# A change to a kernel

A Trainium2 kernel in Tile for eight cores. Each change is traced through the code before it is run; then its result is given, and at the end why.

## The inputs

From the reference program:

~~~python
kernel_name = 'mk_decoder_postln_d1_seqx_r4_1db7b8'
~~~

The reference program's inputs, by name, type and shape, before any split over the cores:

~~~text
x: bfloat16 [8, 512, 256]
ctx_1024: bfloat16 [8, 512, 256]
L0_attn_Wq: bfloat16 [256, 256]
L0_attn_Wkv: bfloat16 [256, 512]
L0_attn_q_g: bfloat16 [16]
L0_attn_q_b: bfloat16 [16]
L0_attn_k_g: bfloat16 [16]
L0_attn_k_b: bfloat16 [16]
L0_attn_Wwin: bfloat16 [256, 32]
L0_attn_bwin: bfloat16 [32]
L0_attn_Wout: bfloat16 [256, 256]
L0_ffn_router_w: bfloat16 [8, 256]
L0_ffn_expert_w1: bfloat16 [8, 1024, 256]
L0_ffn_expert_w2: bfloat16 [8, 256, 1024]
~~~

## The kernel

This version passes the check below.

~~~python
import concourse.bass as bass
import concourse.tile as tile
from concourse import mybir
from concourse.libnrt import PhysicalAddress, get_dma_mask_from_physical, logical_to_physical_core_id
F32 = mybir.dt.float32
BF = mybir.dt.bfloat16
AF = mybir.ActivationFunctionType
OP = mybir.AluOpType
AX = mybir.AxisListType
CORES = ("core_a", "core_b", "hbm")
NW = 17
KB = 48
EPS = 1e-5
def input_shard_spec():
    return {"x": (CORES, None, None), "ctx_1024": (CORES, None, None)}
def kernel(tc, ins, outs):
    nc = tc.nc
    ins = {k: (v[:] if len(v.shape) == 1 else v[:, :] if len(v.shape) == 2 else v[:, :, :]) for k, v in ins.items()}
    x = ins["x"].flatten_outer_dims()
    ctx = ins["ctx_1024"].flatten_outer_dims()
    out = outs[0][:, :, :]
    V, S, G, T, SY = nc.vector, nc.scalar, nc.gpsimd, nc.tensor, nc.sync
    with tc.sbuf_pool(name="cst", bufs=1) as C, \
         tc.sbuf_pool(name="wk", bufs=2) as W, \
         tc.psum_pool(name="ps", bufs=1) as PS, \
         tc.tile_pool(name="dr", bufs=1, space=bass.MemoryType.DRAM) as DR:
        class Banks:
            def __init__(self, banks):
                self.use(banks)
            def use(self, banks):
                self.banks, self.n = banks, 0
            def __call__(self, dt=F32):
                b = self.banks[self.n % len(self.banks)]
                self.n += 1
                return PS.tile([128, 512] if dt == F32 else [128, 1024], dt, tag=f"b{b}", name=f"b{b}")
        ps = Banks(list(range(8)))
        class Pinned:
            def __init__(self, engine):
                self.engine = engine
            def __getattr__(self, name):
                call = getattr(self.engine, name)
                def pinned(*a, **k):
                    r = call(*a, **k)
                    return tc.keep_in_program_order(r) if isinstance(r, bass.BassInstruction) else r
                return pinned
        V, S, T, SY = Pinned(nc.vector), Pinned(nc.scalar), Pinned(nc.tensor), Pinned(nc.sync)
        xT = C.tile([128, 2, 512], BF, name="xT")
        SY.dma_start(out=xT[:], in_=x[:, :], transpose=True)
        wkv = C.tile([128, 2, 512], BF, name="wkv")
        nc.scalar.dma_start(out=wkv[:], in_=ins["L0_attn_Wkv"].rearrange("(k p) n -> p k n", p=128))
        wwin = C.tile([128, 2, 32], BF, name="wwin")
        nc.scalar.dma_start(out=wwin[:], in_=ins["L0_attn_Wwin"].rearrange("(k p) n -> p k n", p=128))
        bwin = C.tile([1, 32], BF, name="bwin")
        nc.scalar.dma_start(out=bwin[:], in_=ins["L0_attn_bwin"].unsqueeze(0))
        wq = C.tile([128, 2, 256], BF, name="wq")
        SY.dma_start(out=wq[:], in_=ins["L0_attn_Wq"].rearrange("(k p) n -> p k n", p=128))
        gb4 = C.tile([16, 4], BF, name="gb4")
        with nc.allow_non_contiguous_dma(reason="four 16-vectors"):
            for i, nm in enumerate(["k_g", "k_b", "q_g", "q_b"]):
                SY.dma_start(out=gb4[:, i:i + 1], in_=ins["L0_attn_" + nm].unsqueeze(1))
        ident = C.tile([128, 128], BF, name="ident")
        V.memset(ident[:], 1.0)
        G.affine_select(ident[:], ident[:], pattern=[[-1, 128]], compare_op=OP.is_equal, fill=0.0, base=0, channel_multiplier=1)
        every = C.tile([128, 8, 4, 256], BF, name="every")
        flat = every[:].rearrange("p r t n -> p (r t n)")
        vr = flat[:, 0:2176].rearrange("p (b n) -> p b n", b=16)
        z = flat[:, 2176:3328].bitcast(F32).rearrange("p (t w h) -> p t w h", t=4, w=9)
        neg = flat[:, 3328:4096]
        lnc = flat[:, 4096:5120].bitcast(F32)
        rsc = flat[:, 5120:5632]
        ones = C.tile([128, 128], BF, name="ones")
        V.memset(ones[:], 1.0)
        busy = Banks([7])()
        for _ in range(32):
            T.matmul(busy[:, 0:128], ones[:], ones[:], start=True, stop=True)
        V.memset(neg, -1e9)
        bm = C.tile([128, 8, 16], BF, name="bm")
        V.memset(bm[:], 1.0 / 16)
        G.affine_select(bm[:], bm[:], pattern=[[-16, 8], [0, 16]], compare_op=OP.is_ge, fill=0.0, base=0, channel_multiplier=1)
        G.affine_select(bm[:], bm[:], pattern=[[16, 8], [0, 16]], compare_op=OP.is_ge, fill=0.0, base=15, channel_multiplier=-1)
        bmf = bm[:].rearrange("p a b -> p (a b)")
        cm = C.tile([128, 128], BF, name="cm")
        V.tensor_sub(cm[:], ident[:], bmf)
        epsc = C.tile([128, 1], F32, name="epsc")
        V.memset(epsc[:], EPS)
        nhalf = C.tile([128, 1], F32, name="nhalf")
        V.memset(nhalf[:], -0.5)
        rr = C.tile([128, 9], F32, name="rr")
        G.iota(rr[:], pattern=[[1, 9]], base=0, channel_multiplier=0, allow_small_or_imprecise_dtypes=True)
        bmc = C.tile([128, 32], BF, name="bmc")
        V.memset(bmc[:], 0.0)
        V.tensor_copy(bmc[:, 0:8], bm[:, :, 0])
        ex = C.tile([128, 4, 128], BF, name="ex")
        for n in range(4):
            V.tensor_copy(ex[:, n].rearrange("p (a b) -> p a b", a=8), ident[:, 32 * n:32 * n + 8].unsqueeze(2).broadcast_to([128, 8, 16]))
        hm = C.tile([128, 4], F32, name="hm")
        V.tensor_add(hm[:], bm[:, 0:4, 0], bm[:, 4:8, 0])
        V.tensor_scalar(hm[:], hm[:], 16.0, None, OP.mult)
        rep = C.tile([16, 8, 16], BF, name="rep")
        V.tensor_copy(rep[:], ident[0:16, 0:16].unsqueeze(1).broadcast_to([16, 8, 16]))
        zr = C.tile([8, 16, 17], BF, name="zr")
        V.memset(zr[:], 0.0)
        V.memset(zr[:, :, 16], 1.0)
        km = C.tile([128, 2, 4, 528], BF, name="km")
        V.memset(km[:, :, :, 0:8], 0.0)
        V.memset(km[:, :, :, 520:528], 0.0)
        vs = C.tile([128, 4, 2, 8, 17], BF, name="vs")
        V.memset(vs[:, :, :, :, 16], 1.0)
        eb = C.tile([128, 4, 16, 64], BF, name="eb")
        (G.memset(eb[:].rearrange("p a b c -> p (a b c)").bitcast(F32), 0.0))
        tiny = C.tile([128, 1], F32, name="tiny")
        S.activation(tiny[:], ones[:, 0:1], AF.Silu)
        pd = DR.tile([512, KB * 16], BF, name="pd")
        vd = DR.tile([528, 272], BF, name="vd")
        for t in range(4):
            S.dma_start(out=pd[t * 128:(t + 1) * 128, :], in_=neg)
        SY.dma_start(out=vd[0:8, :], in_=zr[:].rearrange("p h d -> p (h d)"))
        SY.dma_start(out=vd[520:528, :], in_=zr[:].rearrange("p h d -> p (h d)"))
        ctxT = C.tile([128, 2, 512], BF, name="ctxT")
        SY.dma_start(out=ctxT[:], in_=ctx[:, :], transpose=True)
        xtok = C.tile([128, 4, 256], BF, name="xtok")
        SY.dma_start(out=xtok[:], in_=x.rearrange("(t p) n -> p t n", p=128))
        ctok = C.tile([128, 4, 256], BF, name="ctok")
        SY.dma_start(out=ctok[:], in_=ctx.rearrange("(t p) n -> p t n", p=128))
        wout = C.tile([128, 2, 256], BF, name="wout")
        SY.dma_start(out=wout[:], in_=ins["L0_attn_Wout"].rearrange("(k p) n -> p k n", p=128))
        rw8 = C.tile([8, 256], BF, name="rw8")
        SY.dma_start(out=rw8[:], in_=ins["L0_ffn_router_w"])
        qn = C.tile([128, 2, 512], BF, name="qn")
        hbuf = C.tile([128, 2, 8, 256], BF, name="hbuf")
        hb2 = hbuf[:].rearrange("p a b c -> p a (b c)")
        cen, tm = [hb2[:, i].rearrange("p (n s) -> p n s", n=4) for i in range(2)]
        sqs = {}
        def project(i, c):
            wt = (wkv, wq)[i]
            p = ps()
            for k in range(2):
                T.matmul(p[:], wt[:, k, c * 128: (c + 1) * 128], xT[:, k, :], start=(k == 0), stop=(k == 1))
            s_ = W.tile([128, 512], BF, tag="silu", name="silu", bufs=4)
            S.activation(s_[:], p[:], AF.Silu)
            return s_
        def center(n, s_):
            pc = ps()
            T.matmul(pc[:], cm[:], s_[:], start=True, stop=True)
            if n < 2:
                V.tensor_copy(cen[:, n], pc[:])
            else:
                S.activation(cen[:, n], pc[:], AF.Copy)
            sq = W.tile([128, 512], BF, tag="sq", name="sq", bufs=4)
            V.tensor_tensor(sq[:], cen[:, n], cen[:, n], OP.mult)
            sqs[n] = sq
        sk = [project(0, c) for c in range(2)]
        pw = ps()
        for t in range(4):
            for k in range(2):
                T.matmul(pw[:, t * 32:(t + 1) * 32], xT[:, k, t * 128:(t + 1) * 128], wwin[:, k, :], start=(k == 0), stop=False)
            T.matmul(pw[:, t * 32:(t + 1) * 32], ones[0:1, :], bwin[:], start=False, stop=True)
        wp = C.tile([128, 4, 32], F32, name="wp")
        S.activation(wp[:], pw[:, 0:128].rearrange("p (t n) -> p t n", t=4), AF.Silu)
        sq_ = [project(1, c) for c in range(2)]
        th = C.tile([128, 4, 32], F32, name="th")
        S.activation(th[:], wp[:], AF.Tanh, scale=0.5)
        center(0, sk[0])
        wid = C.tile([128, 4, 16], F32, name="wid")
        V.tensor_scalar(wid[:], th[:, :, 0:16], 4.0, 4.5, OP.mult, OP.add)
        shp = C.tile([128, 4, 16], F32, name="shp")
        V.tensor_scalar(shp[:], th[:, :, 16:32], 4.75, 5.25, OP.mult, OP.add)
        pen = C.tile([128, 4, NW, 16], BF, name="pen")
        pb = C.tile([128, 4, KB, 16], BF, name="pb")
        def slopes(t):
            zt = z[:, t:t + 2]
            V.tensor_tensor(zt, wid[:, t:t + 2].unsqueeze(2).broadcast_to([128, 2, 9, 16]),
                            rr[:].unsqueeze(1).unsqueeze(3).broadcast_to([128, 2, 9, 16]), OP.subtract)
            V.tensor_tensor(zt, zt, shp[:, t:t + 2].unsqueeze(2).broadcast_to([128, 2, 9, 16]), OP.mult)
        def penalties(t):
            V.tensor_scalar(pen[:, t:t + 2, 8:17], z[:, t:t + 2], -1.0, 5000.0, OP.add, OP.mult)
            V.tensor_copy(pen[:, t:t + 2, 0:8], pen[:, t:t + 2, 16:8:-1])
            for u in (t, t + 1):
                dst = bass.AP(pd.tensor, pd.offset + u * 128 * KB * 16, [[32 * KB * 16, 4], [(KB + 1) * 16, 32], [1, NW * 16]])
                SY.dma_start(out=dst, in_=pen[:, u].rearrange("p w h -> p (w h)"))
        def band(t):
            SY.dma_start(out=pb[:, t:t + 2].rearrange("p t k h -> p t (k h)"), in_=pd[t * 128:(t + 2) * 128, :].rearrange("(t p) n -> p t n", p=128))
        slopes(0)
        center(1, sk[1])
        center(2, sq_[0])
        S.activation(z[:, 0:2], z[:, 0:2], AF.Tanh, scale=0.5)
        center(3, sq_[1])
        penalties(0)
        slopes(2)
        for t in range(0, 4, 2):
            p = ps()
            for j in range(2):
                for k in range(2):
                    T.matmul(p[:, j * 256:(j + 1) * 256], xT[:, k, (t + j) * 128:(t + j + 1) * 128], wkv[:, k, 256:512], start=(k == 0), stop=(k == 1))
            for j in range(2):
                S.activation(vs[:, t + j, :, :, 0:16].rearrange("p i j d -> p j i d"),
                             p[:, j * 256:(j + 1) * 256].rearrange("p (j i d) -> p j i d", j=8, i=2), AF.Silu)
        SY.dma_start(out=vd[8:520, :].rearrange("(t p) n -> p t n", p=128), in_=vs[:].rearrange("p t i j d -> p t (i j d)"))
        band(0)
        for i in range(2):
            vsrc = bass.AP(vd.tensor, vd.offset + 136 * i, [[272, KB], [32 * 272, 16], [1, 136]])
            SY.dma_start(out=vr[64 * i:64 * i + KB], in_=vsrc)
        gbf = C.tile([128, 4], F32, name="gbf")
        pg = ps()
        T.matmul(pg[:, 0:4], rep[:].rearrange("p a b -> p (a b)"), gb4[:], start=True, stop=True)
        V.tensor_scalar(gbf[:, 2:4], pg[:, 2:4], 0.25, None, OP.mult)
        V.tensor_copy(gbf[:, 0:2], pg[:, 0:2])
        bh = C.tile([128, 4], F32, name="bh")
        V.tensor_scalar(bh[:], hm[:], gbf[:, 1:2], None, OP.mult)
        pv = ps()
        for n in range(4):
            T.matmul(pv[32 * n:32 * n + 32, :], bmc[:], sqs[n][:], start=True, stop=True)
        S.activation(lnc, pv[:], AF.Ln, bias=epsc[:])
        def ranged(lo, hi, banks):
            w = hi - lo
            ps = Banks(banks)
            S.activation(rsc[:, lo:hi], lnc[:, lo:hi], AF.Exp, scale=-0.5)
            for c in range(2):
                pr = ps()
                for i in range(2):
                    n = 2 * i + c
                    T.matmul(pr[:, i * w:(i + 1) * w], ex[:, n, :], rsc[:, lo:hi], start=True, stop=True)
                for i in range(2):
                    n = 2 * i + c
                    V.scalar_tensor_tensor(tm[:, n, lo:hi], pr[:, i * w:(i + 1) * w], gbf[:, 2 * i:2 * i + 1], cen[:, n, lo:hi], OP.mult, OP.mult)
                for v in (2, 3, 0, 1):
                    if v == 2 or (v == 1 and lo == 0):
                        S.activation(km[:, c, v, 8 + lo:8 + hi], tm[:, c, lo:hi], AF.Identity, bias=bh[:, v:v + 1], scale=hm[:, v:v + 1])
                    else:
                        (G if v == 3 else V).tensor_scalar(km[:, c, v, 8 + lo:8 + hi], tm[:, c, lo:hi], gbf[:, 1:2], hm[:, v:v + 1], OP.add, OP.mult)
                V.tensor_scalar(qn[:, c, lo:hi], tm[:, 2 + c, lo:hi], gbf[:, 3:4], None, OP.add)
        ranged(0, 144, [5, 6])
        S.activation(z[:, 2:4], z[:, 2:4], AF.Tanh, scale=0.5)
        penalties(2)
        band(2)
        V, S, T, SY = nc.vector, nc.scalar, nc.tensor, nc.sync
        w1T = C.tile([128, 8, 2, 1024], BF, name="w1T")
        w2T = C.tile([128, 8, 8, 256], BF, name="w2T")
        for e in range(8):
            for dst, nm in ((w1T, "w1"), (w2T, "w2")):
                d = SY.dma_start(out=dst[:, e], in_=ins["L0_ffn_expert_" + nm][e], transpose=True)
                tc.keep_in_program_order(d)
        cneg = C.tile([128, 128], BF, name="cneg")
        G.memset(cneg[:], 0.0)
        G.affine_select(cneg[:], cneg[:], pattern=[[-1, 128]], compare_op=OP.is_ge, fill=-1e10, base=0, channel_multiplier=1)
        rw = C.tile([128, 2, 8], F32, name="rw")
        rwm = C.tile([8, 1], F32, name="rwm")
        V.tensor_reduce(rwm[:], rw8[:], AX.X, OP.add)
        V.tensor_scalar(rwm[:], rwm[:], 1.0 / 256, None, OP.mult)
        rwc = C.tile([8, 256], F32, name="rwc")
        V.tensor_scalar(rwc[:], rw8[:], rwm[:], None, OP.subtract)
        identf = C.tile([128, 128], F32, name="identf")
        G.tensor_copy(identf[:], ident[:])
        prw = ps()
        for k in range(2):
            T.transpose(prw[:, k * 8:(k + 1) * 8], rwc[:, k * 128:(k + 1) * 128], identf[0:8, 0:8])
        V.tensor_copy(rw[:], prw[:, 0:16].rearrange("p (k e) -> p k e", k=2))
        mean = C.tile([128, 128], BF, name="mean")
        G.memset(mean[:], 1.0 / 256)
        pm = ps()
        for k in range(2):
            T.matmul(pm[:], mean[:], ctxT[:, k, :], start=(k == 0), stop=(k == 1))
        for k in range(2):
            V.tensor_tensor(ctxT[:, k], ctxT[:, k], pm[:], OP.subtract)
        tri = C.tile([128, 128], BF, name="tri")
        G.memset(tri[:], 1.0)
        G.affine_select(tri[:], tri[:], pattern=[[1, 128]], compare_op=OP.is_ge, fill=0.0, base=0, channel_multiplier=-1)
        io = C.tile([128, 256], BF, name="io")
        G.iota(io[:], pattern=[[1, 256]], base=1, channel_multiplier=0, allow_small_or_imprecise_dtypes=True)
        tw = C.tile([128, 4, 8, 2], BF, name="tw")
        for j in range(2):
            G.iota(tw[:, j::2, :, 0], pattern=[[0, 2], [0, 8]], base=128 * j + 1, channel_multiplier=1, allow_small_or_imprecise_dtypes=True)
        Mk = C.tile([128, 4, 8], BF, name="Mk")
        x2h = C.tile([128, 4, 256], BF, name="x2h")
        x2l = C.tile([128, 4, 256], BF, name="x2l")
        ybuf = C.tile([128, 2, 2, 256], BF, name="ybuf")
        yT = C.tile([128, 2, 2, 256], BF, name="yT")
        G.memset(yT[:].rearrange("p a b c -> p (a b c)").bitcast(F32), 0.0)
        G.memset(ybuf[:].rearrange("p a b c -> p (a b c)").bitcast(F32), 0.0)
        mine = C.tile([128, 4, 256], BF, name="mine")
        def ln_stats(src):
            st = W.tile([128, 6], F32, tag="bst", name="bst", bufs=4)
            mv = W.tile([128, 2], F32, tag="bmv", name="bmv", bufs=4)
            V.bn_stats(st[:], src)
            V.bn_aggr(mv[:], st[:])
            r = W.tile([128, 1], F32, tag="r2", name="r2", bufs=4)
            V.tensor_scalar(r[:], mv[:, 1:2], EPS, None, OP.add)
            G.tensor_tensor(r[:], r[:], nhalf[:], OP.pow)
            return mv, r
        def norm(dst, src, mv, r, eng=V):
            eng.tensor_scalar(dst, src, mv[:, 0:1], r[:], OP.subtract, OP.mult)
        def transpose2(ps, dst, src, dt=BF):
            p = ps(dt=dt)
            for k in range(2):
                T.transpose(p[:, k * 128:(k + 1) * 128], src[:, k * 128:(k + 1) * 128], (ident if dt == BF else identf)[:])
            S.activation(dst, p[:, 0:256].rearrange("p (k n) -> p k n", k=2), AF.Copy)
        busy = Banks([7])()
        def warm(*srcs):
            for src in srcs:
                T.matmul(busy[:, 0:src.shape[-1]], ident[:], src, start=True, stop=True)
        def attn(t):
            ps = Banks([2 * t, 2 * t + 1] if t < 2 else [4, 5]) if t < 3 else Banks([6, 5])
            E = eb[:, t].rearrange("p (c g j) k -> p g c j k", c=2, g=2)
            pbt = pb[:, t].rearrange("p k (c g j) -> p g c j k", c=2, g=2)
            mx = W.tile([128, 2, 8], BF, tag="mx", name="mx", bufs=4)
            scs = []
            for g in range(2):
                sc = ps()
                scs.append(sc)
                T.matmul(sc[:, 0:384].rearrange("p (c j k) -> p c j k", c=2, j=4), ident[:], pbt[:, g], start=True, stop=True)
                for c in range(2):
                    for b in range(4):
                        o = t * 128 + b * 32
                        T.matmul(sc[b * 32:(b + 1) * 32, c * 192:(c + 1) * 192].rearrange("p (j k) -> p j k", j=4),
                                 qn[64 * g:64 * g + 64, c, o:o + 32], km[64 * g:64 * g + 64, c, :, o:o + KB],
                                 start=False, stop=True, skip_group_check=True)
            for g in range(2):
                s3 = scs[g][:, 0:384].rearrange("p (h k) -> p h k", k=KB)
                V.tensor_reduce(mx[:, g], s3, AX.X, OP.max, negate=True)
                T.matmul(scs[g][:, 0:384], ident[:], mx[:, g].unsqueeze(2).broadcast_to([128, 8, KB]),
                         start=False, stop=True, skip_group_check=True)
                for c in range(2):
                    S.activation(E[:, g, c, :, 0:KB], scs[g][:, c * 192:(c + 1) * 192].rearrange("p (j k) -> p j k", j=4), AF.Exp)
                yield
            E = eb[:, t]
            pt = ps(dt=BF)
            at = W.tile([128, 8, 128], BF, tag="at", name="at", bufs=3)
            for u in range(2):
                for j in range(4 * u, 4 * u + 4):
                    T.transpose(pt[:, j * 128:(j + 1) * 128], E[:, 2 * j:2 * j + 2, :].rearrange("p a k -> p (a k)"), ident[:])
            for u in range(2):
                S.activation(at[:, 4 * u:4 * u + 4], pt[:, u * 512:u * 512 + 512].rearrange("p (j n) -> p j n", j=4), AF.Copy)
            warm(*[E[:, 8 * u:8 * u + 8, :].rearrange("p a k -> p (a k)") for u in range(2)])
            yield
            pos = [ps(), ps()]
            for j in range(8):
                for i in range(2):
                    for b in range(4):
                        T.matmul(pos[i][b * 32:(b + 1) * 32, j * 17:(j + 1) * 17], at[64 * i:64 * i + KB, j, b * 32:(b + 1) * 32],
                                 vr[64 * i:64 * i + KB, 4 * t + b, j * 17:(j + 1) * 17], start=True, stop=True)
            yield
            warm(at[:, 0:4].rearrange("p j n -> p (j n)"))
            ri = W.tile([128, 2, 8], F32, tag="ri", name="ri", bufs=4)
            ob = W.tile([128, 8, 2, 16], BF, tag="ob", name="ob", bufs=4)
            for i in range(2):
                po3 = pos[i][:, 0:136].rearrange("p (h d) -> p h d", d=17)
                V.reciprocal(ri[:, i], po3[:, :, 16])
                V.tensor_tensor(ob[:, :, i], po3[:, :, 0:16], ri[:, i].unsqueeze(2).broadcast_to([128, 8, 16]), OP.mult)
            yield
            oT = W.tile([128, 2, 128], BF, tag="oT", name="oT", bufs=4)
            transpose2(ps, oT[:], ob[:].rearrange("p j i d -> p (j i d)"))
            pz = ps()
            for c in range(2):
                T.matmul(pz[:, 0:256], oT[:, c, :], wout[:, c, :], start=(c == 0), stop=(c == 1))
            yield
            tz = W.tile([128, 256], F32, tag="tz", name="tz", bufs=2)
            S.activation(tz, pz[:, 0:256], AF.Tanh, scale=0.5)
            V.scalar_tensor_tensor(tz, tz, 1.0, pz[:, 0:256], OP.add, OP.mult)
            y1 = W.tile([128, 256], F32, tag="y1", name="y1", bufs=3)
            V.scalar_tensor_tensor(y1[:], tz, 0.5, xtok[:, t, :], OP.mult, OP.add)
            yield
            y1b = W.tile([128, 256], BF, tag="y1b", name="y1b", bufs=4)
            S.activation(y1b[:], y1[:], AF.Copy)
            y1T = W.tile([128, 2, 128], BF, tag="y1T", name="y1T", bufs=4)
            transpose2(ps, y1T[:], y1b[:])
            warm(y1b[:], y1b[:])
            mv, r = ln_stats(y1[:])
            yield
            n = (t + 1) * 128
            pq = ps()
            for k in range(2):
                T.matmul(pq[:, 0:n], y1T[:, k, :], ctxT[:, k, 0:n], start=(k == 0), stop=False)
            T.matmul(pq[:, n - 128:n], ident[:], cneg[:], start=False, stop=True)
            warm(y1T[:].rearrange("p k n -> p (k n)"))
            ss = W.tile([128, 1], F32, tag="ss", name="ss", bufs=4)
            m = W.tile([128, 1], F32, tag="m", name="m", bufs=4)
            V.tensor_reduce(m[:], pq[:, 0:n], AX.X, OP.max, negate=True)
            r16 = W.tile([128, 1], F32, tag="r16", name="r16", bufs=4)
            V.tensor_scalar(r16[:], r[:], 1.0 / 16, None, OP.mult)
            V.tensor_tensor(m[:], m[:], r16[:], OP.mult)
            yield
            P = W.tile([128, 512], BF, tag="P", name="P", bufs=3)
            S.activation(P[:, 0:n], pq[:, 0:n], AF.Exp, bias=m[:], scale=r16[:], accum_out=ss[:])
            x1 = W.tile([128, 256], F32, tag="x1", name="x1", bufs=4)
            nb = W.tile([128, 1], F32, tag="nb", name="nb", bufs=4)
            V.scalar_tensor_tensor(nb[:], mv[:, 0:1], -1.0, r[:], OP.mult, OP.mult)
            S.activation(x1[:], y1[:], AF.Identity, bias=nb[:], scale=r[:])
            yield
            pt = ps(dt=BF)
            for i in range(t + 1):
                T.transpose(pt[:, i * 128:(i + 1) * 128], P[:, i * 128:(i + 1) * 128], ident[:])
            PT = W.tile([128, 512], BF, tag="PT", name="PT", bufs=2)
            S.activation(PT[:, 0:n], pt[:, 0:n], AF.Copy)
            warm(P[:, 0:n])
            passed.add(t)
            if len(passed) == 4:
                S.activation(W.tile([128, 1], BF, tag="gl", name="gl")[:], PT[:, n - 1:n], AF.Gelu)
            pa = ps()
            for i in range(t + 1):
                T.matmul(pa[:, 0:256], PT[:, i * 128:(i + 1) * 128], ctok[:, i, :], start=(i == 0), stop=(i == t))
            yield
            y2 = W.tile([128, 256], F32, tag="y2", name="y2", bufs=2)
            V.reciprocal(ss[:], ss[:])
            V.scalar_tensor_tensor(y2[:], pa[:, 0:256], ss[:], x1[:], OP.mult, OP.add)
            yield
            y2T = W.tile([128, 2, 128], F32, tag="y2T", name="y2T", bufs=2)
            transpose2(ps, y2T[:], y2[:], F32)
            mv, r = ln_stats(y2[:])
            yield
            pr_ = ps()
            for k in range(2):
                T.matmul(pr_[:, 0:8], y2T[:, k, :], rw[:, k, :], start=(k == 0), stop=(k == 1))
            rs_ = W.tile([128, 8], F32, tag="rs_", name="rs_", bufs=4)
            V.tensor_copy(rs_[:], pr_[:, 0:8])
            m8 = W.tile([128, 8], F32, tag="m8", name="m8", bufs=4)
            V.max(m8[:], rs_[:])
            V.tensor_scalar(Mk[:, t], rs_[:], m8[:, 1:2], None, OP.is_ge)
            routed.add(t)
            dd = W.tile([128, 1], F32, tag="dd", name="dd", bufs=4)
            V.tensor_sub(dd[:], m8[:, 1:2], m8[:, 0:1])
            V.tensor_tensor(dd[:], dd[:], r[:], OP.mult)
            x2 = W.tile([128, 256], F32, tag="x2", name="x2", bufs=3)
            if t < 2:
                norm(x2[:], y2[:], mv, r)
            else:
                nb = W.tile([128, 1], F32, tag="nb2", name="nb2", bufs=2)
                V.scalar_tensor_tensor(nb[:], mv[:, 0:1], -1.0, r[:], OP.mult, OP.mult)
                S.activation(x2[:], y2[:], AF.Identity, bias=nb[:], scale=r[:])
            S.activation(x2h[:, t], x2[:], AF.Copy)
            G.tensor_tensor(x2l[:, t], x2[:], x2h[:, t], OP.subtract)
            S.activation(dd[:], dd[:], AF.Tanh, scale=0.5)
            yield
            e1 = W.tile([128, 8], F32, tag="e1", name="e1", bufs=4)
            E = V if t < 2 else G
            E.tensor_scalar(e1[:], rs_[:], m8[:, 0:1], None, OP.is_equal)
            wb = W.tile([128, 1], F32, tag="wb", name="wb", bufs=4)
            E.tensor_scalar(wb[:], dd[:], 0.5, 0.5, OP.mult, OP.add)
            E.tensor_scalar(e1[:], e1[:], dd[:], None, OP.mult)
            if t < 2:
                V.scalar_tensor_tensor(tw[:, t, :, 1], Mk[:, t], wb[:], e1[:], OP.mult, OP.subtract)
            else:
                mw = W.tile([128, 8], F32, tag="mw", name="mw", bufs=2)
                G.tensor_scalar(mw[:], Mk[:, t], wb[:], None, OP.mult)
                G.tensor_tensor(tw[:, t, :, 1], mw[:], e1[:], OP.subtract)
            yield
        I32 = mybir.dt.int32
        ET = mybir.EngineType
        shc = C.tile([1, 4], I32, name="shc")
        for i, c in enumerate((1, 2, 128, 256)):
            G.memset(shc[:, i:i + 1], c)
        eps = Banks([0, 1, 2])
        Rs, pouts, xss, PTs = {}, {}, {}, {}
        opened = []
        def phases(i):
            ps = eps
            h, e = divmod(i, 8)
            rn = T.shape_register(16 * h + e)
            P = W.tile([128, 2, 256], BF, tag="Pe", name="Pe", bufs=3)
            for j in range(2):
                V.tensor_scalar(P[:, j, :], io[:], Rs[h][:, j, e:e + 1], None, OP.is_equal)
            yield
            px = ps()
            for k in range(2):
                for j in range(2):
                    T.matmul(px[:, k * 256:(k + 1) * 256].shape_from_register(rn), x2h[:, 2 * h + j, k * 128:(k + 1) * 128],
                             P[:, j, :].shape_from_register(rn), start=(j == 0), stop=(j == 1))
            pi = ps()
            for c in range(2):
                for j in range(2):
                    T.matmul(pi[:, 2 * c:2 * c + 2], P[:, j, c * 128:(c + 1) * 128], tw[:, 2 * h + j, e, :], start=(j == 0), stop=(j == 1))
            yield
            xs = W.tile([128, 2, 256], BF, tag="xs", name="xs", bufs=3)
            rv = V.shape_register(8 * h + e)
            V.tensor_copy(xs[:].shape_from_register(rv), px[:].rearrange("p (k n) -> p k n", k=2).shape_from_register(rv))
            inf = W.tile([128, 4], F32, tag="inf", name="inf", bufs=3)
            V.tensor_copy(inf[:], pi[:, 0:4])
            xss[i] = xs
            yield
            PT = W.tile([128, 2, 256], BF, tag="PT8", name="PT8", bufs=5)
            for c in range(2):
                (G if c and h and i not in (11, 12) else V).tensor_scalar(PT[:, c], io[:], inf[:, 2 * c:2 * c + 1], inf[:, 2 * c + 1:2 * c + 2], OP.is_equal, OP.mult)
            PTs[i] = PT
        def lists(h):
            t0, ps = 2 * h, eps
            pr = ps()
            for j in range(2):
                T.matmul(pr[0:1, 16:24], ones[:, 0:1], Mk[:, t0 + j], start=(j == 0), stop=(j == 1))
            for j in range(2):
                T.matmul(pr[:, j * 8:(j + 1) * 8], tri[:], Mk[:, t0 + j], start=True, stop=(j == 0))
                if j:
                    T.matmul(pr[:, 8:16], ones[:], Mk[:, t0], start=False, stop=True)
            yield
            cf = W.tile([1, 16], F32, tag="cf", name="cf")
            V.tensor_scalar(cf[:, 8:16], pr[0:1, 16:24], 128.0, 127.0, OP.is_gt, OP.mult)
            ci = W.tile([1, 20], I32, tag="ci", name="ci")
            V.tensor_copy(ci[:, 16:20], shc[:])
            V.tensor_scalar(ci[:, 0:8], pr[0:1, 16:24], 1.0, None, OP.max)
            V.tensor_scalar(ci[:, 8:16], cf[:, 8:16], 1.0, None, OP.add)
            R = W.tile([128, 2, 8], F32, tag="R", name="R", bufs=2)
            V.tensor_tensor(R[:], pr[:, 0:16].rearrange("p (t e) -> p t e", t=2), Mk[:, t0:t0 + 2], OP.mult)
            Rs[h] = R
            if h:
                yield
            else:
                opened.append(phases(0))
                next(opened[0])
            _, cnt = nc.values_load_multi_w_load_instructions(ci[:, :], engines=(ET.PE, ET.Activation, ET.DVE), min_val=1, max_val=256,
                                                              skip_runtime_bounds_check_because="the counts are clamped to 1..256")
            one, two, c128, c256 = cnt[16:20]
            for e in range(0, 8, 4):
                T.move_shape([T.shape_register(16 * h + e + i) for i in range(4)], [[(one, cnt[e + i])] for i in range(4)])
            for e in range(0, 8, 4):
                T.move_shape([T.shape_register(16 * h + 8 + e + i) for i in range(4)], [[(one, cnt[8 + e + i])] for i in range(4)])
            for e in range(0, 8, 4):
                S.move_shape([S.shape_register(16 * h + e + i) for i in range(4)], [[(one, cnt[e + i]), (c256, two)] for i in range(4)])
            for e in range(0, 8, 4):
                S.move_shape([S.shape_register(16 * h + 8 + e + i) for i in range(4)], [[(one, cnt[8 + e + i]), (c128, two)] for i in range(4)])
            yield
            if not h:
                next(opened[0])
            for e in range(0, 8, 4):
                V.move_shape([V.shape_register(8 * h + e + i) for i in range(4)], [[(one, cnt[e + i]), (c256, two)] for i in range(4)])
            yield
        def accumulator(h):
            t0 = 2 * h
            pout = Banks([3 + 4 * h])()
            pouts[h] = pout[:].rearrange("p (t n) -> p t n", t=2)
            for i, part in enumerate((x2h, x2l)):
                tc.keep_in_program_order(T.matmul(pout[:], ident[:], part[:, t0:t0 + 2].rearrange("p t n -> p (t n)"), start=(i == 0), stop=True,
                                                  skip_group_check=i > 0))
        def experts():
            ps = eps
            def start():
                d0, d1 = opened[0], phases(1)
                next(d0)
                next(d1)
                yield
                next(d1)
                while len(passed) < 4:
                    yield
                up(0)
                yield
                for g in (d1, d0, d1):
                    next(g, None)
                yield
            def dispatch(i):
                for _ in phases(i):
                    pass
            def up(i):
                h, e = divmod(i, 8)
                rn, ra, hb, xs = T.shape_register(16 * h + e), S.shape_register(16 * h + e), hbuf[:, e % 2], xss[i]
                for f in range(0, 8, 2):
                    p = ps()
                    for g in range(2):
                        for k in range(2):
                            T.matmul(p[:, g * 256:(g + 1) * 256].shape_from_register(rn), w1T[:, e, k, (f + g) * 128:(f + g + 1) * 128],
                                     xs[:, k, :].shape_from_register(rn), start=(k == 0), stop=(k == 1))
                    S.activation(hb[:, f:f + 2, :].shape_from_register(ra), p[:].rearrange("p (g n) -> p g n", g=2).shape_from_register(ra), AF.Gelu)
            def down(i):
                h, e = divmod(i, 8)
                rn, ra, hb, yt = T.shape_register(16 * h + e), S.shape_register(16 * h + e), hbuf[:, e % 2], yT[:, e % 2]
                py = ps()
                for k in range(2):
                    for f in range(8):
                        T.matmul(py[:, k * 256:(k + 1) * 256].shape_from_register(rn), w2T[:, e, f, k * 128:(k + 1) * 128],
                                 hb[:, f, :].shape_from_register(rn), start=(f == 0), stop=(f == 7))
                S.activation(yt[:].shape_from_register(ra), py[:].rearrange("p (k n) -> p k n", k=2).shape_from_register(ra), AF.Copy)
            def turn(i):
                h, e = divmod(i, 8)
                rt, rc, rv, yt, yb = (T.shape_register(16 * h + 8 + e), S.shape_register(16 * h + 8 + e),
                                      V.shape_register(8 * h + e), yT[:, e % 2], ybuf[:, e % 2])
                pt = ps()
                py = pt[:, 0:128].bitcast(BF)
                for k in range(2):
                    T.transpose(py[:, k * 128:(k + 1) * 128], yt[:, k, 0:128], ident[:])
                p1 = pt[:, 256:512]
                for k in range(2):
                    T.matmul(p1[:, k * 128:(k + 1) * 128].shape_from_register(rt), yt[:, k, 128:256], ident[:].shape_from_register(rt), start=True, stop=True)
                V.tensor_copy(yb[:, 0], py)
                S.activation(yb[:, 1].rearrange("p (k n) -> p k n", k=2).shape_from_register(rc),
                             p1.rearrange("p (k n) -> p k n", k=2).shape_from_register(rc), AF.Copy)
            def combine(i):
                h, e = divmod(i, 8)
                rc, yb, PT = T.shape_register(16 * h + 8 + e), ybuf[:, e % 2], PTs[i]
                for j in range(2):
                    T.matmul(pouts[h][:, j], PT[:, 0, j * 128:(j + 1) * 128], yb[:, 0], start=False, stop=True, skip_group_check=True)
                for j in range(2):
                    for k in range(2):
                        T.matmul(pouts[h][:, j, k * 128:(k + 1) * 128].shape_from_register(rc), PT[:, 1, j * 128:(j + 1) * 128],
                                 yb[:, 1, k * 128:(k + 1) * 128].shape_from_register(rc), start=False, stop=True, skip_group_check=True)
            def finish_(h):
                st = W.tile([128, 2, 6], F32, tag="fst", name="fst", bufs=2)
                mv = W.tile([128, 2, 2], F32, tag="fmv", name="fmv", bufs=2)
                r = W.tile([128, 2], F32, tag="fr", name="fr", bufs=2)
                nb = W.tile([128, 1], F32, tag="fnb", name="fnb", bufs=2)
                for j in range(2):
                    V.bn_stats(st[:, j], pouts[h][:, j])
                for j in range(2):
                    V.bn_aggr(mv[:, j], st[:, j])
                V.tensor_scalar(r[:], mv[:, :, 1], EPS, None, OP.add)
                G.tensor_tensor(r[:], r[:], nhalf[:].broadcast_to([128, 2]), OP.pow)
                yield
                yield
                V.scalar_tensor_tensor(nb[:], mv[:, 1, 0:1], -1.0, r[:, 1:2], OP.mult, OP.mult)
                pin = tc.keep_in_program_order
                pin(S.activation(mine[:, 2 * h + 1, :], pouts[h][:, 1], AF.Identity, bias=nb[:], scale=r[:, 1:2]))
                pin(V.tensor_scalar(mine[:, 2 * h, :], pouts[h][:, 0], mv[:, 0, 0:1], r[:, 0:1], OP.subtract, OP.mult))
                yield
            yield from start()
            pre, end = None, None
            for i in range(16):
                if i == 0:
                    order(False)
                if {2, 3} <= ready and len(ps.banks) == 3:
                    ps.banks = [0, 1, 2, 4, 5, 6]
                if i + 2 < 16:
                    dispatch(i + 2)
                    yield
                if i + 1 < 16:
                    up(i + 1)
                    yield
                if i > 1:
                    if i in (2, 10):
                        accumulator(i // 8)
                    combine(i - 2)
                    yield
                if i:
                    turn(i - 1)
                    yield
                down(i)
                yield
                if pre is None and i >= 2:
                    while not {2, 3} <= ready:
                        yield
                    pre = lists(1)
                    next(pre)
                elif pre is not None:
                    next(pre, None)
                if i == 3:
                    tc.keep_in_program_order(nc.vector.memset(every[0:1, 0, 0, 0:1], 0.0))
                if i == 9:
                    end = finish_(0)
                if end is not None:
                    next(end, None)
            combine(14)
            turn(15)
            yield
            combine(15)
            yield
            yield from finish_(1)
        def run(gens):
            live = list(gens)
            while live:
                for g in list(live):
                    if next(g, "end") == "end":
                        live.remove(g)
        def delayed(g, n):
            for _ in range(n):
                yield
            yield from g
        ready, passed, routed = set(), set(), set()
        def tile_(t):
            yield from attn(t)
            ready.add(t)
        def order(fixed):
            nonlocal V, S, T
            V, S, T = [Pinned(e) if fixed else e for e in (nc.vector, nc.scalar, nc.tensor)]
        def moe():
            while not {0, 1} <= routed:
                yield
            order(True)
            yield from lists(0)
            yield from experts()
        def ranges():
            for i, (lo, hi) in enumerate(((144, 328), (328, 512))):
                ranged(lo, hi, [2 + 2 * i, 3 + 2 * i])
                yield
            G.memset(hbuf[:].rearrange("p a b c -> p (a b c)").bitcast(F32), 0.0)
        run([tile_(0), ranges()] + [delayed(tile_(t), n) for t, n in ((1,1),(2,3),(3,4))] + [moe()])
        CH = [list(range(8))]
        ENG = [mybir.EngineType.SP, mybir.EngineType.Activation, mybir.EngineType.Pool]
        pid = nc.partition_id(engines=ENG)
        with tc.collective(replica_groups=CH, shared_outs=[every[:]], sems=5) as cc:
            for h in range(2):
                inc = [0] * 4
                for arm in tc.SwitchCoreId([mybir.EngineType.Pool], n=128):
                    r = arm.logical % 8
                    dst = logical_to_physical_core_id(arm.logical - r, arm.node_id_4, trn_type="TRN2")
                    mask = get_dma_mask_from_physical(arm.pa.phys, dst)
                    to = PhysicalAddress.from_phys(dst)
                    cc.remote_dma(every[:, r, 2 * h:2 * h + 2], mine[:, 2 * h:2 * h + 2, :], remote_sem=cc.sems[h * (1 + r // 2)],
                                  pid=to.pnc, routing_id=to.rid, dma_engine_mask=mask)
                    inc[r // 2] += bin(mask).count("1") if arm.logical < 8 else 0
                o = out.rearrange("r (t p) n -> p r t n", p=128)
                with tc.If(pid == 0):
                    if h == 0:
                        cc.wait_inc(cc.sems[0], sum(inc), acquire=[every[:, :, 0:2]])
                        for t in range(2):
                            SY.dma_start(out=o[:, :, t], in_=every[:, :, t, :])
                    else:
                        for q in range(4):
                            cc.wait_inc(cc.sems[1 + q], inc[q], acquire=[every[:, 2 * q:2 * q + 2, 2:4]])
                            for t in range(2, 4):
                                (SY, S)[q % 2].dma_start(out=o[:, 2 * q:2 * q + 2, t], in_=every[:, 2 * q:2 * q + 2, t, :])
~~~

## The check

Each version is built for the chip and then run in the instruction-level simulator with its race detector on. The run must end, and the outputs must be finite and agree with the reference within bounds. A version can fail by a data race, a semaphore race, a deadlock, NaN or inf, wrong values, a read of memory that it has not written, or a refusal by the build. The simulator fills memory that was never written with NaN and refuses most reads of bytes that still belong to an earlier tile. Tile gives a tile its slot at its first write; tiles of one tag take their slots in the order in which the code first writes them, while other ready work may be reordered; a deadlock over slots is found when the kernel is built.

## Change 1, to the kernel above

~~~diff
--- before.py
+++ after.py
@@ -442,6 +442,7 @@
                 mw = W.tile([128, 8], F32, tag="mw", name="mw", bufs=2)
                 G.tensor_scalar(mw[:], Mk[:, t], wb[:], None, OP.mult)
                 G.tensor_tensor(tw[:, t, :, 1], mw[:], e1[:], OP.subtract)
+            weighed.add(t)
             yield
         I32 = mybir.dt.int32
         ET = mybir.EngineType
@@ -517,6 +518,8 @@
                 S.move_shape([S.shape_register(16 * h + 8 + e + i) for i in range(4)], [[(one, cnt[8 + e + i]), (c128, two)] for i in range(4)])
             yield
             if not h:
+                while not {0, 1} <= weighed:
+                    yield
                 next(opened[0])
             for e in range(0, 8, 4):
                 V.move_shape([V.shape_register(8 * h + e + i) for i in range(4)], [[(one, cnt[e + i]), (c256, two)] for i in range(4)])
@@ -535,10 +538,10 @@
                 next(d0)
                 next(d1)
                 yield
-                next(d1)
                 while len(passed) < 4:
                     yield
                 up(0)
+                next(d1)
                 yield
                 for g in (d1, d0, d1):
                     next(g, None)
@@ -658,7 +661,7 @@
             for _ in range(n):
                 yield
             yield from g
-        ready, passed, routed = set(), set(), set()
+        ready, passed, routed, weighed = set(), set(), set(), set()
         def tile_(t):
             yield from attn(t)
             ready.add(t)
@@ -676,7 +679,8 @@
                 ranged(lo, hi, [2 + 2 * i, 3 + 2 * i])
                 yield
             G.memset(hbuf[:].rearrange("p a b c -> p (a b c)").bitcast(F32), 0.0)
-        run([tile_(0), ranges()] + [delayed(tile_(t), n) for t, n in ((1,1),(2,3),(3,4))] + [moe()])
+        m = moe()
+        run([tile_(0), ranges(), delayed(tile_(1), 1), m, delayed(tile_(2), 3), m, delayed(tile_(3), 4), m])
         CH = [list(range(8))]
         ENG = [mybir.EngineType.SP, mybir.EngineType.Activation, mybir.EngineType.Pool]
         pid = nc.partition_id(engines=ENG)
~~~

### Trace

1. Hunks in order. (a) `weighed.add(t)` follows the last `tw[:, t, :, 1]` write in `attn`. (b) `lists(0)` gains `while not {0, 1} <= weighed: yield` before `next(opened[0])`. (c) In `start()` the second `next(d1)` moves behind `up(0)`; this touches tags b0, b1, b2. (d) `weighed` becomes a set. (e) The generator `m` is placed three times in the run list, after tiles 1, 2 and 3. No shape, semaphore or pool size is altered.

2. Does one generator listed three times break `run`? `list(live)` is a copy. When `m` ends, `live.remove(g)` drops one entry; each remaining entry gets "end" from the exhausted generator and drops another. Three removals follow, and nothing calls `m` from inside itself. The name `weighed` is bound before `run` starts any generator.

3. Rounds by hand. `attn` has 15 steps: two scores, then 11 = `passed`, 14 = `routed`, 15 = `weighed`. Tile 1 is at step k in round k+1, tile 2 in k+3, tile 3 in k+4.
Round 15: tile 1 routes; `m` sets `order(True)` and writes `pr`; tile 2 step 12; `m` does the counts, the first stage of `phases(0)` and the shape moves; tile 3 step 11 (passed reaches 4); `m` finds weighed = {0} and yields.
Round 16: tile 1 step 15; `m` writes `px`, `pi` and the V moves; tile 2 step 13; `m` does `next(d0)`, `next(d1)`; tile 3 step 12; `m` runs `up(0)` then `next(d1)`.
Round 17: the `(d1, d0, d1)` loop, then `order(False)`.

4. Is `tw` read before it is written? `pi` multiplies by `tw[:, 2 * h + j, e, :]` for tiles 0 and 1. Column 0 comes from the iota; column 1 comes from step 15, in round 15 for tile 0 and 16 for tile 1. Without the gate, `m`'s third visit in round 15 would have traced the read too early; the new loop holds it until round 16. `x2h` and `Mk` are traced in step 14, ahead of `m`.

5. Banks of `eps` = [0, 1, 2]. `pr` takes 0, `px0` 1, `pi0` 2. `up(0)` takes 0, 1, 2, 0; then `px1` takes 1 and `pi1` takes 2. Readers: `pr` by `cf`, `ci`, `R`; `px0` and `pi0` by `next(d0)` before `up(0)`; each `up` tile by its Gelu in the same trip. Every slot's previous readers are traced before its next first write, so these tags are satisfiable in plain program order.

6. Does pinning close a cycle, now that tile 2 step 12 and tile 3 step 11 are pinned too? Tiles 2 and 3 share bank 5. Both alternate over 13 allocations, so `pt` of step 11 and `y2T` fall on bank 5. First writes run tile 3 `pt` (round 15), tile 2 `y2T` (16), tile 3 `y2T` (17); each earlier tile's S copy is traced before the next. `y2` with two slots: tile 2 needs tile 0's, whose last reader `norm` is in round 14; tile 3 needs tile 1's, read in round 15. `PT` likewise has its tile 1 readers in round 12. Each pinned wait points backward.

7. Does `m` overtake tiles 2 and 3 later? Round 19 reaches `turn(0)`, `down(1)`, `dispatch(4)`; round 20 reaches `accumulator(0)` on bank 3, last used by tile 1, which finished. `while not {2, 3} <= ready` stops i = 2 before `lists(1)`. Banks 4 to 6 join only once both are ready. Bank 7 is taken for `pouts[1]` at i = 10, after the last `warm`. The `every` memset at i = 3 follows all `vr` reads.

8. Data of `up(0)`: `xss[0]` is set by `next(d0)`, and the T and S shape registers are moved in round 15. The V register is moved in round 16 before the `xs` copy. `hbuf`'s memset in `ranges` comes in round 3. `d1` still makes four advances, so `xss[1]` and `PTs[1]` exist before `up(1)`. PT8 holds at most items i-2 to i+2, five of five slots. `dispatch(8)` at i = 6 follows the fourth step of `lists(1)` at i = 5; that count goes by i, not by rounds.

9. Cross-engine waits are derived from the traced accesses, and PSUM groups are unchanged: the Trainium skill's PSUM page says a starting matmul clears bits over its bank and quadrants, and `px`'s two column groups still run one after the other. The riskiest new access is the earlier `tw` read in `pi`, closed by `while not {0, 1} <= weighed`. The forecast is a pass.

Verdict before the run: it passes the check (chance of passing: 87 in 100).

### Result

The version passed the check.

## Why change 1 passed

A near version read memory that it had not written, or went out of bounds:

~~~text
concourse.bass_interp.WorkerFailure: Worker process crashed during simulation: 1 (exit code 1), 2 (exit code 1), 3 (exit code 1), 4 (exit code 1), 5 (exit code 1), 6 (exit code 1), 7 (exit code 1), 8 (exit code 1)
Worker 1 raised RuntimeError: Attempt to read data for sbuf tensor tw_394 (id: 62) accessed memory that's partially uninitialized
(The other workers' errors are in this exception's `raised`, and on stderr.)
~~~

From that version to this one:

~~~diff
--- before.py
+++ after.py
@@ -443,4 +443,5 @@
                 G.tensor_scalar(mw[:], Mk[:, t], wb[:], None, OP.mult)
                 G.tensor_tensor(tw[:, t, :, 1], mw[:], e1[:], OP.subtract)
+            weighed.add(t)
             yield
         I32 = mybir.dt.int32
@@ -518,4 +519,6 @@
             yield
             if not h:
+                while not {0, 1} <= weighed:
+                    yield
                 next(opened[0])
             for e in range(0, 8, 4):
@@ -536,8 +539,8 @@
                 next(d1)
                 yield
-                next(d1)
                 while len(passed) < 4:
                     yield
                 up(0)
+                next(d1)
                 yield
                 for g in (d1, d0, d1):
@@ -659,5 +662,5 @@
                 yield
             yield from g
-        ready, passed, routed = set(), set(), set()
+        ready, passed, routed, weighed = set(), set(), set(), set()
         def tile_(t):
             yield from attn(t)
~~~

The place easiest to break is `pi` in `phases(0)`, which multiplies by `tw[:, 2 * h + j, e, :]` for tiles 0 and 1. Column 0 comes from the iota. Column 1 is written in the fifteenth step of `attn`: round 15 for tile 0, round 16 for tile 1.

Listing `m` three times lets it advance three steps a round. In round 15 tile 1 only reaches its fourteenth step, `routed.add(t)`; `m` then does `pr`, then the counts, and at its third visit stands at `next(opened[0])`. Here `while not {0, 1} <= weighed` holds it. Tile 1 adds itself early in round 16, ahead of every visit of `m` in that round, so `px` and `pi` are issued after the write.

The near version has the same run list but lacks this gate. Its third visit in round 15 issues `pi` before tile 1's column 1 exists, and the message names that tensor: `tw_394`, "partially uninitialized". The deciding rule is that Tile derives waits from the accesses in the order in which the code issues them, so an earlier read gets no wait on a later write; the message bears this out. The near version also kept `next(d1)` ahead of `up(0)`. No run separates that move from the gate, but by the round count it is not what failed.

On a chip. No chip run of this version is shown, and a pass in the simulator leaves that open.

The trace in hindsight. The forecast was right, and step 4 decided it: it found the early read of `tw` and the gate that closes it, which the near run confirms.

One step has false words. Step 7 says "`while not {2, 3} <= ready` stops i = 2 before `lists(1)`". Tile 3 enters `ready` in round 20, and `m` reaches that test at its second visit in round 21, so the loop yields zero times here; it guards but does not stop anything.

The other counts recount correctly: fifteen steps in `attn`, bank 5 for the step-11 `pt` and for `y2T`, banks 0, 1, 2, 0 for `up(0)`, four advances of `d1`, five slots of PT8. The pass settles the open doubts on slot cycles under the earlier pinning and on the repeated generator.

To carry over. When a generator is advanced more often per round, list each tensor that its next stage reads and find the round in which the other generators write it; gate on the write itself (`weighed`), not on an earlier milestone such as `routed`.
